# A change to a kernel

A Trainium2 kernel in raw Bass. Each change is traced through the code before it is run; then its result is given, and at the end why.

## The inputs

From the reference program:

~~~python
kernel_name = 'mk_adaln_ffn_d2_seqx_r4_6dad5e'
~~~

The reference program's inputs, by name, type and shape:

~~~text
x: float32 [8, 256, 1024]
itok_B_0_7: int32 [8]
itok_B_0_23: int32 [8]
L0_cond_W: float32 [1024, 1024]
L0_cond_Wr: float32 [8, 1024]
L0_cond_A: float32 [8, 16, 1024]
L0_cond_B: float32 [8, 1024, 16]
L0_ffn_route_w: float32 [8, 1024]
L0_ffn_A: float32 [8, 16, 1024]
L0_ffn_Bw: float32 [8, 1024, 16]
L1_cond_W: float32 [1024, 1024]
L1_cond_b: float32 [1024]
L1_cond_lora_As: float32 [32, 1024, 16]
L1_cond_lora_Bs: float32 [32, 16, 1024]
L1_ffn_W_base: float32 [1024, 1024]
L1_ffn_b_base: float32 [1024]
L1_ffn_W_router: float32 [8, 1024]
L1_ffn_A: float32 [8, 16, 1024]
L1_ffn_B: float32 [8, 1024, 16]
~~~

## The kernel

This version passes the check below. Parts that the changes do not touch are left out, as marked.

~~~python
from contextlib import ExitStack
import concourse.bass as bass
from concourse import mybir
P = 128
F32 = mybir.dt.float32
F32R = mybir.dt.float32r
U32 = mybir.dt.uint32
I32 = mybir.dt.int32
ALU = mybir.AluOpType
ACT = mybir.ActivationFunctionType
NB, TPB, K, E, R, D = 8, 2, 8, 8, 16, 1024
ER = E * R
RC = E + ER
MC = RC + D
ZC = R + RC
DW = 256
SW = (R + MC - DW) // 2
KH = K // 2
Y_OF = [(0, DW - ZC), (DW - ZC, SW), (DW - ZC + SW, SW)]
CHUNKS = [(0, DW - R), (DW - R, SW), (DW - R + SW, SW)]
# ... lines 21 to 26 stand in the diff
    ctx = ExitStack()
    with ctx:
        def sb(name, shape, dt=F32, where=None):
            return (where or ctx).enter_context(nc.sbuf_tensor(name, shape, dt))
        def twin(name, shape, where=None):
            with ExitStack() as landing:
                raw = sb(f"{name}_raw", shape, where=landing)
            return sb(name, shape, F32R, where), raw
        def sem(name):
            return ctx.enter_context(nc.semaphore(name))
        C0hi = sb("C0hi", [P, K, C0C], F32R)
        C0lo, C0raw = twin("C0lo", [P, K, C0C])
        with ExitStack() as adapters:
            b0hi, (b0lo, b0raw) = sb("b0hi", [P, D], F32R, adapters), twin("b0lo", [P, D], adapters)
        BwThi = sb("BwThi", [P, D], F32R)
# ... lines 42 to 48 stand in the diff
            ws_hi.append(sb("ws_hi1", [P, D], F32R, fold))
            ws.append(twin("ws_lo1", [P, D], fold))
        ws_lo = [t for t, _ in ws]
        ybuf = [sb(f"ybuf{i}", [P, D]) for i in range(2)]
        x_raw0 = sb("x_raw0", [P, 2 * D])
        ident = sb("ident", [P, P])
        iota = sb("iota", [P, E])
        ids = sb("ids", [1, 2 * NB], I32)
        lang = sb("lang", [P, NB], I32)
        langf = sb("langf", [P, NB])
# ... lines 59 to 65 stand in the diff
        wzThi, wzTlo = sb("wzThi", [P, P], F32R), sb("wzTlo", [P, P], F32R)
        x_raw1 = sb("x_raw1", [P, 2 * D])
        def gate_tiles(n):
            return dict(lg=sb(f"lg{n}", [P, E]), mx=sb(f"mx{n}", [P, 8]), ix=sb(f"ix{n}", [P, 8], U32),
                        ixf=sb(f"ixf{n}", [P, 2]), ex=sb(f"ex{n}", [P, 1]), den=sb(f"den{n}", [P, 1]),
                        w=sb(f"w{n}", [P, 2]), ga=sb(f"ga{n}", [P, E]), gb=sb(f"gb{n}", [P, E]),
                        g=sb(f"g{n}", [P, E]))
        G0, G1, GT = gate_tiles("c"), gate_tiles("f"), gate_tiles("t")
        w1raw = x_raw1[:, D:2 * D]
        G, G_raw = [], []
        def right_factors(p):
            with ExitStack() as raw:
                G_raw.append(sb(f"G_raw{p}", [P, 7, 2, SW], where=raw))
            G.append(sb(f"G{p}", [P, 7, 2, SW], F32R))
        right_factors(0)
        Mdir = sb("Mdir", [P, 2, K, DW], F32R)
        with ExitStack() as fe:
            fe_keep = [sb("fe_keep_hi", [P, MC], F32R, fe), sb("fe_keep_lo", [P, MC], F32R, fe)]
        with ExitStack() as fold:
            b_acc = sb("b_acc", [P, MC], where=fold)
            with ExitStack() as second_tile:
# ... lines 87 to 93 stand in the diff
            bs_hi_t, (bs_lo_t, bs_place) = sb("bs_hi_t", [P, D], F32R, first), twin("bs_lo_t", [P, D], first)
            with ExitStack() as landing:
                bs_raw = sb("bs_raw", [P, D], where=landing)
            w0s_hi, w0s = sb("w0s_hi", [P, D], F32R, first), twin("w0s_lo", [P, D], first)
        right_factors(1)
        w0_own, w0_ws, w0_bs = (w0s_hi, *w0s), [(ws_hi[i], *ws[i]) for i in range(2)], (bs_hi_t, bs_lo_t, bs_place)
        W0_HOME = [w0_own, w0_ws[0], w0_ws[1], w0_bs, (b0hi, b0lo, b0raw), w0_own, xT_second, w0_ws[1]]
        xT_first = [w0_bs, xT_second]
        with ExitStack() as second:
            Wb_of = [None, None, None]
            for c in (1, 2, 0):
                Wb_of[c] = [sb(f"WbThi{c}", [P, K, CHUNKS[c][1]], F32R, second),
                            *twin(f"WbTlo{c}", [P, K, CHUNKS[c][1]], second)]
# ... lines 107 to 113 stand in the diff
        x_raw = [x_raw0, x_raw1]
        LX, LY = [slot_early[0], slot_late], [slot_u[1], slot_u[0]]
        LZ, LV = slot_early[1], slot_u[2]
        banks = ctx.enter_context(nc.psum_tensor("banks", [P, 8, 512], F32))
        p0, pt = banks[:, 3, :], banks[:, 4, :]
        zd = [banks[:, i, 0:DW] for i in (0, 7)]
        ca, cb, cd, ce = (banks[:, i, 0:SW] for i in (5, 1, 2, 6))
        x1w = banks[:, 0, :]
        pt_h1, pt_hg, pt_wz, pt_wh = (pt[:, P * i:P * (i + 1)] for i in range(4))
        ident_ready = sem("ident_ready")
        gp_step = sem("gp_step")
        memsets_done = sem("memsets_done")
        bias_step = sem("bias_step")
        ids_in, lang_in, bcol_in, bbase_in = sem("ids_in"), sem("lang_in"), sem("bcol_in"), sem("bbase_in")
        r0_in, r0_hi, r0_lo = sem("r0_in"), sem("r0_hi"), sem("r0_lo")
# ... lines 129 to 145 left out
        m_done, m_hi, m_lo = sem("m_done"), sem("m_hi"), sem("m_lo")
# ... lines 147 to 150 left out
        e_in, f_in, as_in = sem("e_in"), sem("f_in"), sem("as_in")
# ... lines 152 to 167 left out
        hs_hi, hs_ready, ths_done, hsT_ready = sem("hs_hi"), sem("hs_ready"), sem("ths_done"), sem("hsT_ready")
        z1_done, wz_ready, twz_done = sem("z1_done"), sem("wz_ready"), sem("twz_done")
        wzT_hi, wzT_lo = sem("wzT_hi"), sem("wzT_lo")
        lora_done, y_act, y_dve = sem("lora_done"), sem("y_act"), sem("y_dve")
# ... lines 172 to 175 left out
        def y_parts(o):
            parts = []
            for c, (y0, n) in enumerate(Y_OF):
                y, end = max(o * P, y0), min((o + 1) * P, y0 + n)
                if y < end:
                    parts.append((c, y - y0 + (RC if c == 0 else 0), y - o * P, end - y))
            return parts
        def split_of(hi, lo, k):
            return rows(hi, k), rows(lo, k)
# ... lines 185 to 187 left out
        def m_psum(par, c):
            n = CHUNKS[c][1]
            at = 512 - n if c == 0 else 0
            return banks[:, M_BANKS[par] + c, at:at + n]
# ... lines 192 to 200 left out
        def direct(which, row):
            return Mdir[:, which, row, R:DW]
# ... lines 203 to 211 left out
        d0w = banks[:, 7, 0:2 * RC]
        def c0_sum_of(g):
            return C0raw[:, 2 * g:2 * g + 2, ER + E:C0C]
        def c0_pair(g, part):
            return banks[:, C0_BANKS[g]:C0_BANKS[g] + 2, part * RC:(part + 1) * RC]
# ... lines 217 to 223 left out
        F_PARTS = [(0, 0, 2), (0, 2, 4), (0, 4, K), *((c, k, k + 2) for c in (1, 2) for k in range(0, K, 2))]
        def f_part(i, which):
            c, k0, k1 = F_PARTS[i]
            return Wb_of[c][which][:, k0:k1, :]
        def a0_part(t):
            return t[:, :, 0:RC]
        def by_batch(t):
            return t[:, :].rearrange("p (n k) -> p k n", k=K)
        def k_first(t):
            return t[:, :].rearrange("p (k n) -> p k n", k=K)
        def half_of(t, h):
            return t[:, h * KH * P:(h + 1) * KH * P]
        def raw_block(raw, i, j):
            return raw[:, i * D + j * KH * P:i * D + (j + 1) * KH * P]
        def left_of(turn):
# ... lines 239 to 244 stand in the diff
            return raw[:, :].rearrange("p (half k c) -> p k half c", half=2, k=K)[:, 2 * g:2 * g + 2]
        def by_half(t):
            return t.rearrange("p (k half c) -> p k half c", k=2, half=2)
        def wait_earlier(eng, s, n):
            if not isinstance(n, int) or n > 0:
                eng.wait_ge(s, n)
        @block.sync
        def _(sp):
            def load(dst, src, s):
                return sp.dma_start(dst, src).then_inc(s, 16)
            def load_f(i):
                c, k0, k1 = F_PARTS[i]
                load(f_part(i, 2), (F0, F1, F2)[c][k0 // 2] if c else F0[:, k0:k1, :], f_raw_in[i])
            def load_wf(i):
                s, k0, k1 = WF_PARTS[i]
# ... lines 260 to 284 left out
            for half in range(2):
                load(x_raw0[:, half * D:(half + 1) * D], xT[0, :, half * D:(half + 1) * D], x0_in[half])
            load_w1(2)
            load(bcol[:, :], b1, bcol_in)
            load(x_raw1[:, 0:D], xT[1, :, 0:D], x2_in[0])
            sp.wait_ge(m_done, m_count(1, 2))
            load_w0(2)
            def store_fe(c):
# ... lines 293 to 295 left out
                sp.dma_start(fe_hi_dram[0:P, s], fe_keep[0][:, s].bitcast(F32)).then_inc(fe_stored, 16)
                sp.dma_start(fe_lo_dram[0:P, s], fe_keep[1][:, s].bitcast(F32)).then_inc(fe_stored, 16)
# ... lines 298 to 302 left out
            load_w0(4)
            store_fe(2)
            sp.wait_ge(c0_used, 1)
            load_w0(5)
            sp.wait_ge(fe_stored, 96)
            load_w0(6)
            sp.wait_ge(c0_used, 3)
            load_w0(7)
            sp.wait_ge(c0_used, 5)
            load(BwTraw[:, :], Bw, bw_in)
            sp.wait_ge(w1_hi, 1)
            sp.wait_ge(w1_lo, 1)
            load_w1(3)
            sp.wait_ge(acc_step, 1)
            load(b_acc[0:1, RC:MC], b_base.rearrange("(a o) -> a o", a=1), bbase_in)
            for s in range(4, K):
# ... lines 319 to 325 stand in the diff
            def load_fb(b):
                for p, src in blocks:
                    sp.dma_start(Fbuf[p:p + R, :].bitcast(F32), src[bass.ds(b * R, R), RC:MC]).then_inc(f_in, 16)
            def load_as(b, guard):
                slot = sp.value_load(ids[0:1, bass.ds(NB + b, 1)], min_val=0, max_val=lora_As.shape[0] - 1)
                src = lora_As[bass.ds(slot, 1), :, :].rearrange("s p (k r) -> p (s k) r", k=K)
                if guard:
                    sp.wait_ge(as_hi, b)
                    sp.wait_ge(as_lo, b)
                sp.dma_start(asraw[:, :, :], src).then_inc(as_in, 16)
            def load_x(b, half, raw):
                load(raw[:, half * D:(half + 1) * D], xT[bass.ds(b, 1), :, half * D:(half + 1) * D]
                     .rearrange("b p c -> p (b c)"), x_in[half])
            load_as(0, False)
            sp.wait_ge(w1_hi, K - 2)
            sp.wait_ge(w1_lo, K - 2)
            load(x_raw1[:, D:2 * D], xT[1, :, D:2 * D], x2_in[1])
            sp.wait_ge(brow_hi, 3)
            sp.wait_ge(brow_lo, 3)
# ... lines 345 to 359 stand in the diff
                def store(half):
                    sp.dma_start(outf[bass.ds(m * P + half * P, P), :], ybuf[half][:, :]).then_inc(y_out[half], 16)
                if not last:
                    load_as(b + 1, True)
                if more_x:
                    sp.wait_ge(s_raw, b * 4 + 4)
                    load_x(b + 2, 0, x_raw[turn])
                if not last:
                    sp.wait_ge(z1_done, m + 2)
                    load_e(b + 1)
                if more_x:
                    sp.wait_ge(s34_lo, b * 2 + 2)
                    load_x(b + 2, 1, x_raw[turn])
                if not last:
                    sp.wait_ge(lora_done, b * 6 + 6)
                    load_fb(b + 1)
# ... lines 376 to 387 left out
                sp.dma_start(rows_of[1][:, early:D], ybuf[1][:, early:D]).then_inc(y_out[1], 16)
                sp.wait_ge(y_dve, b * 3 + 3)
                sp.dma_start(rows_of[0][:, early:D], ybuf[0][:, early:D]).then_inc(y_out[0], 16)
# ... lines 391 to 402 left out
        def _(gp):
            gp.memset(ident[:, :], 0.0).then_inc(gp_step, 1)
            gp.wait_ge(gp_step, 1)
            gp.affine_select(out=ident[:, :], in_=ident[:, :], compare_op=ALU.not_equal, fill=1.0,
                             base=0, pattern=[[-1, P]], channel_multiplier=1).then_inc(ident_ready, 1)
            gp.iota(iota[:, :], pattern=[[1, E]], base=0, channel_multiplier=0,
                    allow_small_or_imprecise_dtypes=True).then_inc(gp_step, 1)
            gp.memset(ones[:, :], 1.0).then_inc(gp_step, 1)
            gp.dma_start(ids[0:1, 0:NB], lang_ids.rearrange("(a b) -> a b", a=1)).then_inc(ids_in, 16)
            gp.dma_start(ids[0:1, NB:2 * NB], slot_ids.rearrange("(a b) -> a b", a=1)).then_inc(ids_in, 16)
            gp.wait_ge(wf_hi, 5)
            gp.dma_start(lang[:, :], lang_ids.rearrange("(a b) -> a b", a=1).broadcast_to([P, NB])).then_inc(lang_in, 16)
            gp.wait_ge(fe_stored, 96)
            gp.memset(b_acc[:, :], 0.0).then_inc(acc_step, 1)
            def sub(out_, a, b):
                return gp.tensor_tensor(out_, a, b, ALU.subtract)
            def xT_lo_part(t, half, raw):
                for h in range(2):
                    gp.wait_ge(xT_hi, t * 2 + h - 1)
                    sub(half_of(xs[1], h), raw_block(raw, half, h), half_of(xs[0], h).bitcast(F32)).then_inc(xT_lo, 1)
            def s_lo_part(q, turn, n):
                left = left_of(turn)[("S3", "S4")[n]]
                gp.wait_ge(s_hi, q * 4 + 3 + n)
                sub(left[:, 1, :], raw_block(x_raw[turn], 1, n), left[:, 0, :].bitcast(F32)).then_inc(s34_lo, 1)
            xT_lo_part(2, 0, x_raw[1])
            gp.wait_ge(m_kept, 4)
            gp.wait_ge(m_done, m_count(K - 1, 1))
            r11, r12, r21, r22 = (m_raw[:, i, :] for i in range(4))
            sub(right_raw(2, T1), r12, r11).then_inc(g2_raw, 1)
            sub(right_raw(2, T3), r22, r12).then_inc(g2_raw, 1)
            gp.wait_ge(g2_raw, 1)
            sub(right_raw(2, T2), r22, right_raw(2, T1)).then_inc(g2_raw, 1)
            gp.wait_ge(g2_raw, 3)
# ... lines 436 to 441 stand in the diff
                    gp.wait_ge(hg_ready, a + 1)
                    xT_lo_part(a + 1, 1, x_raw[1 - turn])
                    gp.wait_ge(hg_ready, a + 2)
                s_lo_part(b, turn, 0)
                s_lo_part(b, turn, 1)
                if has_n:
                    gp.wait_ge(wh_ready, a + 2)
                    xT_lo_part(n, 0, x_raw[turn])
            slot(0, 0, True, True)
            with gp.Fori(0, 2) as i:
                for turn in (1, 0):
                    slot(i * 2 + 2 - turn, turn, True, True)
            slot(NB - 3, 1, True, True)
            slot(NB - 2, 0, True, False)
            slot(NB - 1, 1, False, False)
        @block.scalar
        def _(act):
            def hi_half(done, nth, dst, src, ready):
                act.wait_ge(done, nth)
                act.activation(dst, src, ACT.Copy).then_inc(ready, 1)
            def f_split(i):
                hi_half(f_raw_in[i], 16, f_part(i, 0), f_part(i, 2), f_hi)
            def wf_split(i):
                hi_half(wf_in[i], 16, wf_part(i, ws_hi), wf_part(i, ws_place), wf_hi)
            def w0_split(j):
                hi, _, raw = W0_HOME[j]
                hi_half(w0_in[j], 16, hi[:, :], raw[:, :], w0_hi)
            def x_first(half):
                hi_half(x0_in[half], 16, xT_first[half][0][:, :], x_raw0[:, half * D:(half + 1) * D], xT_hi)
            def w1_split(s):
                hi_half(w1_in, 16 * (s - 1), ws_hi[s % 2][:, :], w1raw, w1_hi)
            def c0_half_part(g):
                hi_half(c0_used, 2 * g + 2, c0_sum_of(g), c0_pair(g, 1), c0_half)
            def c0_part(g):
                hi_half(c0_sum, g + 1, C0hi[:, 2 * g:2 * g + 2, ER + E:C0C], c0_sum_of(g), c0_hi)
            def xT_part(t, half, raw, landed, nth):
                if not isinstance(t, int) or t > 2:
# ... lines 479 to 490 left out
            def hgT_part(t):
                wait_earlier(act, z0_done, t)
                hi_half(thg_done, t + 1, hgThi[:, :], pt_hg, hgT_hi)
            def whT_part(t, half):
                wait_earlier(act, x1w_done, (t - half) * 2)
                hi_half(twh_done, t + 1, whThi[:, half * P:(half + 1) * P], pt_wh, whT_hi)
            def a_part(q, turn, nth):
                name, i, j, free = A_ORDER[nth]
                wait_earlier(act, p_done, q * 7 - 7 + free if not isinstance(q, int) or q > 0 else 0)
                hi_half(x1_sum, q * 4 + (2 if nth < 2 else 4), left_of(turn)[name][:, 0, :],
                        raw_block(x_raw[turn], i, j), a_hi)
            def s_part(q, turn, nth):
                name = ("S1", "S2", "S3", "S4")[nth]
                if nth < 2:
                    wait_earlier(act, p_done, q * 7 - 1 + nth if not isinstance(q, int) or q > 0 else 0)
                elif nth == 2:
                    act.wait_ge(h1_done, q * 2 + 2)
                else:
                    act.wait_ge(p_done, q * 7 + 1)
                j = (1, 1, 0, 1)[nth]
                hi_half(s_raw, q * 4 + (1, 3, 2, 4)[nth], left_of(turn)[name][:, 0, :], raw_block(x_raw[turn], 1, j), s_hi)
            def keep_p1(b):
                act.wait_ge(p_done, b * 7 + 1)
                wait_earlier(act, y_out[0], b * 16)
                y0, n = Y_OF[1]
                act.activation(ybuf[0][:, y0:y0 + n], ca, ACT.Copy).then_inc(p1_kept, 1)
            def y_direct(b, half, nth=None):
                act.wait_ge(lora_done, b * 6 + (nth or 3 * half + 1))
                wait_earlier(act, y_out[half], b * 16)
                y0, n = Y_OF[0]
                act.activation(ybuf[half][:, y0:y0 + n], dir_y(half), ACT.Copy).then_inc(y_act, 1)
            def y_c11(b):
                act.wait_ge(p_done, b * 7 + 5)
# ... lines 524 to 532 stand in the diff
            def as_part(b):
                act.wait_ge(as_in, b * 16 + 16)
                wait_earlier(act, h1_done, b * 2)
                act.activation(Mdir[:, 0, :, 0:R], asraw[:, :, :], ACT.Copy).then_inc(as_hi, 1)
            def keep_fe(c):
                c0, n = CHUNKS[c]
                act.wait_ge(fe_done, c + 1)
                act.activation(fe_keep[0][:, c0:c0 + n], m_psum(0, c), ACT.Copy, scale=2.0).then_inc(fe_hi, 1)
            def keep(out_, src, ready):
                act.activation(out_, src, ACT.Copy).then_inc(ready, 1)
            wf_split(0)
            f_split(0)
            f_split(1)
            wf_split(1)
            wf_split(2)
            wf_split(3)
# ... lines 549 to 552 left out
            hi_half(bs_in, 16 * NB, k_first(bs_hi_t), by_batch(bs_raw), bs_hi)
# ... lines 554 to 558 left out
            hi_half(r0_in, 16, R0Thi, R0raw, r0_hi)
            hi_half(b0_in, 16, b0hi[:, :], b0raw[:, :], b0_hi)
            hi_half(a0_in, 16, a0_part(C0hi), a0_part(C0raw), a0_hi)
# ... lines 562 to 577 left out
            hi_half(d0w_done, 1, D0raw[:, :], d0w[:, RC:2 * RC], d0w_half)
# ... lines 579 to 598 left out
            hi_half(bw_in, 16, BwThi[:, :], BwTraw[:, :], bw_hi)
# ... lines 600 to 661 left out
            def slot(b, turn, has_a, has_n):
                m, a, n, q = b * 2, b * 2 + 2, b * 2 + 4, b + 1
                if not isinstance(b, int) or b > 0:
                    s_part(b, turn, 1)
                if has_a:
                    exp0(a)
                if isinstance(b, int) and b == 0:
                    s_part(b, turn, 1)
                if has_a:
                    if isinstance(b, int) and b == 0:
                        xT_part(a + 1, 1, x_raw[1 - turn], x2_in[1], 16)
                    else:
                        xT_part(a + 1, 1, x_raw[1 - turn], x_in[1], b * 16)
                    hgT_part(a)
                if isinstance(b, int) and b == 0:
# ... lines 677 to 684 stand in the diff
                keep_p1(b)
                s_part(b, turn, 3)
                exp1(m + 1)
                wzT_part(m)
                if has_a:
                    exp0(a + 1)
                    hgT_part(a + 1)
                if has_n:
                    xT_part(n, 0, x_raw[turn], x_in[0], b * 16 + 16)
                y_direct(b, 0)
                wzT_part(m + 1)
                if has_a:
                    whT_part(a + 1, 1)
                    as_part(b + 1)
                    a_part(q, 1 - turn, 0)
# ... lines 700 to 715 left out
        def _(dve):
            def lo(out_, src, hi, scale=1.0):
                return dve.scalar_tensor_tensor(out=out_, in0=src, scalar=scale, in1=hi.bitcast(F32),
                                                op0=ALU.mult, op1=ALU.subtract)
            def lo_in(hi_ready, nth, low, raw, hi, ready, scale=1.0):
                dve.wait_ge(hi_ready, nth)
                lo(low, raw, hi, scale).then_inc(ready, 1)
            def f_split(i):
                lo_in(f_hi, i + 1, f_part(i, 1), f_part(i, 2), f_part(i, 0), f_lo)
            def wf_split(i):
                lo_in(wf_hi, i + 1, wf_part(i, ws_lo), wf_part(i, ws_place), wf_part(i, ws_hi), wf_lo)
            def w0_split(j):
                hi, low, raw = W0_HOME[j]
                lo_in(w0_hi, j + 1, low[:, :], raw[:, :], hi[:, :], w0_lo)
            def x_first(half):
                dve.wait_ge(xT_hi, half + 1)
                lo(xT_first[half][1][:, :], x_raw0[:, half * D:(half + 1) * D], xT_first[half][0][:, :]).then_inc(xT_lo, 1)
            def w1_split(s):
                dve.wait_ge(w1_hi, s - 1)
                lo(ws_lo[s % 2][:, :], w1raw, ws_hi[s % 2][:, :]).then_inc(w1_lo, 1)
# ... lines 736 to 743 stand in the diff
            def c0_part(g):
                k = slice(2 * g, 2 * g + 2)
                lo_in(c0_hi, g + 1, C0lo[:, k, ER + E:C0C], c0_sum_of(g), C0hi[:, k, ER + E:C0C], c0_lo)
            def language_bias():
                dve.wait_ge(lang_in, 16)
                dve.tensor_copy(langf[:, :], lang[:, :]).then_inc(bias_step, 1)
                dve.wait_ge(bias_step, 3)
                dve.wait_ge(gp_step, 2)
                for b in range(NB):
                    dve.tensor_scalar(bias[:, b * E:(b + 1) * E], iota[:, :], langf[:, b:b + 1], LANG_BIAS,
                                      ALU.is_equal, ALU.mult).then_inc(bias_step, 1)
                dve.wait_ge(bias_step, 3 + NB)
            G_STEPS = 8
            def iota_there():
                dve.wait_ge(gp_step, 2)
            def spread(out_, h, g):
                return dve.tensor_tensor(out_.rearrange("p (e r) -> p e r", e=E), h.rearrange("p (e r) -> p e r", e=E),
                                         g[:, :].unsqueeze(2).broadcast_to([P, E, R]), ALU.mult)
# ... lines 762 to 769 left out
            def gates_from(G, logits, t, step, max_ready, exp_ready, meanwhile=None):
                def at(n):
# ... lines 772 to 776 left out
                at(1)
# ... lines 778 to 782 left out
                at(3)
                dve.reciprocal(G["w"][:, 0:1], G["den"][:, :]).then_inc(step, 1)
                at(4)
# ... lines 786 to 788 left out
                at(5)
                dve.tensor_scalar(G["gb"][:, :], iota[:, :], G["ixf"][:, 1:2], G["w"][:, 1:2],
                                  ALU.is_equal, ALU.mult).then_inc(step, 1)
                at(7)
                dve.tensor_tensor(G["g"][:, :], G["ga"][:, :], G["gb"][:, :], ALU.add).then_inc(step, 1)
                at(8)
            def gates1(t, half, meanwhile):
                dve.wait_ge(z1_done, t + 1)
                dve.tensor_copy(G1["lg"][:, :], zd[half][:, R:R + E]).then_inc(lg1_ready, 1)
# ... lines 798 to 801 left out
                spread(wz[:, :], zd[half][:, R + E:ZC], G1["g"]).then_inc(wz_ready, 1)
            def top1(t):
                TOP = 3
                def at(n):
# ... lines 806 to 815 left out
                at(1)
                dve.tensor_copy(GT["ixf"][:, :], GT["ix"][:, 0:2]).then_inc(top_step, 1)
                at(2)
                dve.tensor_scalar(GT["g"][:, :], iota[:, :], GT["ixf"][:, 0:1], GT["mx"][:, 0:1],
                                  ALU.is_equal, ALU.mult).then_inc(top_step, 1)
                at(3)
                wait_earlier(dve, twh_done, t)
                spread(wh[:, :], p0[:, z + E:C0C], GT["g"]).then_inc(wh_ready, 1)
            def hgT_part(t):
                dve.wait_ge(hgT_hi, t + 1)
                lo(hgTlo[:, :], pt_hg, hgThi[:, :]).then_inc(hgT_lo, 1)
            def whT_part(t, half):
                dve.wait_ge(whT_hi, t + 1)
                s = slice(half * P, (half + 1) * P)
                lo(whTlo[:, s], pt_wh, whThi[:, s]).then_inc(whT_lo, 1)
            def wzT_part(t):
                dve.wait_ge(wzT_hi, t + 1)
                lo(wzTlo[:, :], pt_wz, wzThi[:, :]).then_inc(wzT_lo, 1)
# ... lines 834 to 836 left out
            def a_part(q, turn, nth, place=None):
# ... lines 838 to 840 left out
                lo(left[:, 1, :], raw_block(x_raw[turn], i, j), left[:, 0, :]).then_inc(a_lo, 1)
            def s_part(q, turn, nth):
                left = left_of(turn)[("S1", "S2")[nth]]
                dve.wait_ge(s_hi, q * 4 + nth + 1)
                lo(left[:, 1, :], raw_block(x_raw[turn], 1, 1), left[:, 0, :]).then_inc(s12_lo, 1)
# ... lines 846 to 878 left out
            def y_c21(b):
                dve.wait_ge(lora_done, b * 6 + (5 if b < NB - 1 else 4))
                dve.wait_ge(c_kept, b * 3 + 3)
                y0, n = Y_OF[1]
                add_y(1, 1, ce, ybuf[1][:, y0:y0 + n], y_dve)
            def y_c22(b):
                dve.wait_ge(lora_done, b * 6 + (6 if b < NB - 1 else 5))
                if b < NB - 1:
                    dve.wait_ge(y_act, b * 3 + 3)
                y0, n = Y_OF[2]
                add_y(1, 2, cb, ybuf[1][:, y0:y0 + n], y_dve)
            def y_c12(b):
                dve.wait_ge(p_done, b * 7 + 7)
                if b < NB - 1:
                    dve.wait_ge(y_act, b * 3 + 2)
                y0, n = Y_OF[2]
# ... lines 895 to 905 stand in the diff
            def keep_fe(c):
                c0, n = CHUNKS[c]
                dve.wait_ge(fe_hi, c + 1)
                lo(fe_keep[1][:, c0:c0 + n], m_psum(0, c), fe_keep[0][:, c0:c0 + n], 2.0).then_inc(fe_lo, 1)
            def b_times(first, last):
                for nth in range(first, last):
                    k, n = nth // 2, nth % 2
                    for c, (c0, w) in enumerate(CHUNKS):
                        dve.wait_ge(acc_step, 3 * nth + c - 1 if nth else 1)
                        dve.scalar_tensor_tensor(out=b_acc[:, c0:c0 + w], in0=Wb_of[c][n][:, k, :].bitcast(F32),
                                                 scalar=bcol[:, k:k + 1], in1=b_acc[:, c0:c0 + w],
                                                 op0=ALU.mult, op1=ALU.add).then_inc(acc_step, 1)
            def add_ident(s):
                par, row = s % 2, M_ROWS[s]
                parts = y_parts(row)
                dve.wait_ge(m_done, m_count(s, parts[-1][0]))
                for c, at, o0, n in parts:
                    diag = m_psum(par, c)[:, at:at + n]
                    ins = dve.tensor_tensor(diag, diag, ident[:, o0:o0 + n], ALU.add)
                ins.then_inc(m_ident, 1)
            def sub(out_, a, b, ready):
                return dve.tensor_tensor(out_, a, b, ALU.subtract).then_inc(ready, 1)
            def lo_right(p, which, src, ready=None):
                hi, low = right(p, which)
                ins = lo(low, src, hi)
                if ready:
                    ins.then_inc(ready, 1)
            def fold_rows(s):
# ... lines 934 to 939 left out
                lo(direct(1, row), m_psum(par, 0), direct(0, row)).then_inc(m_lo, 1)
# ... lines 941 to 982 left out
            dve.tensor_tensor(D0raw[:, :], d0w[:, 0:RC], D0raw[:, :], ALU.add).then_inc(d0w_sum, 1)
            dve.wait_ge(d0w_hi, 1)
            lo(D0lo[:, :], D0raw[:, :], D0hi[:, :], 2.0).then_inc(d0w_lo, 1)
# ... lines 986 to 1027 left out
            for s in (LAST, K - 1):
                dve.wait_ge(m_hi, m_hi_at(s, 1))
                lo(direct(1, M_ROWS[s]), m_psum(s % 2, 0), direct(0, M_ROWS[s])).then_inc(m_lo, 1)
            as_part(0)
            for c, (c0, n, _) in enumerate(BIAS_PARTS):
# ... lines 1033 to 1036 left out
                lo(b_acc[32:64, c0:c0 + n].bitcast(F32R), bias_psum(c)[32:64, :], b_acc[32:64, c0:c0 + n])\
# ... lines 1038 to 1135 left out
        def _(pe):
# ... lines 1137 to 1144 left out
            def small0(t, left, landed):
                pe.wait_ge(xT_lo, landed)
                for k in range(K):
                    ins = three(p0[:, 0:C0C], left(k), (C0hi[:, k, :], C0lo[:, k, :]),
                                k == 0, k == K - 1, skip_group_check=True)
                ins.then_inc(p0_done, 1)
            def turn_small(s, nth, dst, src, done):
                pe.wait_ge(s, nth)
                pe.transpose(dst, src, ident[:, :]).then_inc(done, 1)
# ... lines 1154 to 1157 left out
            def ffn0(q, g, bank):
                for n in range(2):
                    ins = three(bank[:, n * 2 * P:(n + 1) * 2 * P], split_of(BwThi, BwTlo, 2 * g + n),
                                (whThi[:, :], whTlo[:, :]), n == 0, n == 1, skip_group_check=True)
                ins.then_inc(x1w_done, 1)
            def first_tile(t):
                return lambda k: (rows(xT_first[t][0], k), rows(xT_first[t][1], k))
            def m_steps(par, c, k0, k1):
                for k in range(k0, k1):
                    ins = three(m_psum(par, c), split_of(ws_hi[par], ws_lo[par], k),
                                (Wb_of[c][0][:, k, :], Wb_of[c][1][:, k, :]), k == 0, k == K - 1)
                if k1 == K:
                    ins.then_inc(m_done, 1)
# ... lines 1171 to 1195 left out
            for c in range(3):
                if c == 1:
                    pe.wait_ge(m_lo, m_lo_at(0, 3))
                for k in range(K):
                    ins = three(m_psum(0, c), split_of(bs_hi_t, bs_lo_t, k),
                                (Wb_of[c][0][:, k, :], Wb_of[c][1][:, k, :]), k == 0, k == K - 1)
                ins.then_inc(fe_done, 1)
# ... lines 1203 to 1205 left out
            for j in range(K):
                ins = with_both(d0w, split_of(b0hi, b0lo, j), R0T[:, j, :], j == 0, j == K - 1)
            ins.then_inc(d0w_done, 1)
            for k in range(K):
# ... lines 1210 to 1212 left out
                for j in range(K):
                    ins = with_both(banks[:, C0_BANKS[k // 2] + k % 2, 0:2 * RC], split_of(W0_HOME[k][0], W0_HOME[k][1], j),
                                    R0T[:, j, :], j == 0, j == K - 1)
                ins.then_inc(c0_used, 1)
# ... lines 1217 to 1275 left out
            pe.wait_ge(bias_step, 3)
            def main_tile(k):
                return rows(xs[0], k), rows(xs[1], k)
            def slot(b, turn, has_a, has_n, first=False):
# ... lines 1280 to 1285 left out
                if first:
                    steps = steps[:KH] + [(i, k) for i in (1, 2, 3) for k in range(KH - 1)] + [(i, KH - 1) for i in (1, 2, 3)] + steps[4 * KH:]
                def before(i):
                    if i == 0:
                        wait_earlier(pe, y_act, b * 3 - 1 if not first else 0)
                    elif i == 1:
                        pe.wait_ge(s12_lo, b * 2 + 2)
                        wait_earlier(pe, y_dve, b * 3 if not first else 0)
                        if first:
                            pe.wait_ge(g3_lo, 3)
                    elif i == 2:
                        wait_earlier(pe, y_dve, b * 3 - 1 if not first else 0)
                    elif i == 3:
                        wait_earlier(pe, y_dve, b * 3 - 2 if not first else 0)
# ... lines 1300 to 1307 left out
                def main_to(until):
                    for step in range(done[0], until):
                        if step < 2 * K:
                            half, k = step // K, step % K
                            name = ("A11", "A12", "A21", "A22")[step // KH]
                            if step == 0:
                                pe.wait_ge(a_lo, b * 4 + (2 if first else 3))
                                if first:
                                    pe.wait_ge(m_lo, m_lo_at(K - 1, 1))
                            if step == K:
                                wait_earlier(pe, y_act, b * 3 if not first else 0)
                                pe.wait_ge(a_lo, b * 4 + 4)
                                if first:
                                    pe.wait_ge(g3_lo, 2)
                            ins = three(zd[half][:, :], (rows(left[name][:, 0, :], k % KH), rows(left[name][:, 1, :], k % KH)),
                                        (Mdir[:, 0, k, :], Mdir[:, 1, k, :]), k == 0, k == K - 1, skip_group_check=True)
                            if k == K - 1:
                                ins.then_inc(h1_done, 1)
                        else:
                            i, k = steps[step - 2 * K]
                            name, which, bank, fresh = PRODUCTS[i]
                            if k == 0:
                                before(i)
                            if first and step == 2 * K:
                                pe.wait_ge(g_lo, 8)
                                pe.wait_ge(g2_lo, 7)
                            if first and k == KH - 1:
                                pe.wait_ge(g3_lo, {B11: 1, B22: 2, B21: 3, T2: 4, T4: 5, T1: 6, T3: 7}[which])
                            ins = three(bank, (rows(left[name][:, 0, :], k), rows(left[name][:, 1, :], k)),
                                        right(k, which), fresh and k == 0, k == KH - 1, skip_group_check=True)
                            if k == KH - 1:
                                ins.then_inc(p_done, 1)
                        done[0] = step + 1
                def lora(t, half, part):
                    y0, w = Y_OF[part]
                    y, s = ((dir_y(0), ca, cd), (dir_y(1), ce, cb))[half][part], slice(y0, y0 + w)
                    three(y, (wzThi[:, :], wzTlo[:, :]), (B1Thi[:, s], B1Tlo[:, s]), False, False,
# ... lines 1345 to 1356 stand in the diff
                    pe.wait_ge(x1_sum, b * 4 + 3)
                    small0(a, main_tile, a * 2)
                pe.wait_ge(as_lo, b + 1)
                late = 3 if first else 0
                main_to(14 + late)
                if has_a:
                    turn_small(hg_ready, a + 1, pt_hg, hg[:, :], thg_done)
# ... lines 1364 to 1373 stand in the diff
                    turn_small(wh_ready, a + 1, pt_wh, wh[:, :], twh_done)
                main_to(22 + late)
                if has_a:
                    small0(a + 1, main_tile, a * 2 + 2)
                    pe.wait_ge(whT_lo, a + 1)
                main_to(26 if first else 22 if has_a else 26)
                turn_small(wz_ready, m + 1, pt_wz, wz[:, :], twz_done)
                main_to(34 if first else 30)
                pe.wait_ge(wzT_lo, m + 1)
                if has_a:
                    turn_small(hg_ready, a + 2, pt_hg, hg[:, :], thg_done)
                if has_a and not first:
# ... lines 1386 to 1392 stand in the diff
                lora(m, 0, 1)
                pe.wait_ge(c_kept, b * 3 + 2)
                lora(m, 0, 2)
                if first:
                    add_lora0(a + 1)
                turn_small(wz_ready, m + 2, pt_wz, wz[:, :], twz_done)
                main_to(37 if first else 36)
                pe.wait_ge(wzT_lo, m + 2)
                main_to(39 if first else 36)
                if has_a:
                    turn_small(wh_ready, a + 2, pt_wh, wh[:, :], twh_done)
                main_to(41 if first else 38)
                if has_a:
                    pe.wait_ge(whT_lo, a + 2)
                    for g in range(4):
# ... lines 1408 to 1412 left out
                        main_to((42, 43, 44, 44)[g] if first else (39, 40, 42, 43)[g])
# ... lines 1414 to 1417 left out
                main_to(44 if has_a else 42)
                pe.wait_ge(c_kept, b * 3 + 3)
                lora(m + 1, 1, 2)
                if not has_a:
                    main_to(44)
                    lora(m + 1, 1, 0)
            slot(0, 0, True, True, first=True)
# ... lines 1425 to 1433 left out
def kernel(**inputs):
# ... lines 1435 to 1442 left out
    def by_er(t):
        return t.transpose(0, 2, 1).reshape(ER, D)
    ffn1 = by_c(_np.concatenate([W_router, A1.reshape(ER, D), Wb]))
    f0, f1, f2 = (ffn1[:, :, c0:c0 + n] for c0, n in CHUNKS)
    laid = dict(
        xT=x.reshape(NB, TPB, P, K, P).transpose(0, 4, 1, 3, 2).reshape(NB, P, TPB * D),
        lang_ids=lang_ids, slot_ids=slot_ids, W0=W0.reshape(K, P, K, P).transpose(2, 1, 0, 3).reshape(K, P, D),
        R0=by_c(_np.concatenate([route_w, A0f.reshape(ER, D)])),
        A0=by_c(_np.concatenate([A0c.reshape(ER, D), Wr0])),
        B0=B0.reshape(E, K, P, R).transpose(2, 1, 0, 3).reshape(P, D),
        Bw=by_er(Bw),
        W1=W1.reshape(K, P, K, P).transpose(2, 1, 0, 3).reshape(K, P, D),
        b1=b1.reshape(K, P).T,
        lora_As=lora_As.reshape(-1, K, P, R).transpose(0, 2, 1, 3).reshape(-1, P, K * R),
        lora_Bs=lora_Bs.reshape(-1, R, K, P).transpose(0, 3, 1, 2).reshape(-1, P, R * K),
# ... lines 1458 to 1472 left out
~~~

## The check

Each version is built for the chip and then run in the instruction-level simulator with its race detector on. The run must end, and the outputs must be finite and agree with the reference within bounds. A version can fail by a data race, a semaphore race, a deadlock, NaN or inf, wrong values, a read of memory that it has not written, or a refusal by the build. The simulator fills memory that was never written with NaN and refuses most reads of bytes that still belong to an earlier tile.

## Change 1, to the kernel above

~~~diff
--- before.py
+++ after.py
@@ -21,6 +21,7 @@
 def adaln_ffn(nc, xT, lang_ids, slot_ids, W0, R0, A0, B0, Bw, W1, b1, lora_As, lora_Bs, F0, F1, F2, b_base, B1, out):
     C0C = ER + E + RC
     LANG_BIAS = 5.0
+    HP = P // 2
     outf = out.rearrange("b s d -> (b s) d")
     fe_hi_dram = nc.dram_tensor("fe_hi_dram", (P + 1, MC), F32, kind="Internal").ap()
     fe_lo_dram = nc.dram_tensor("fe_lo_dram", (P + 1, MC), F32, kind="Internal").ap()
@@ -42,7 +43,7 @@
         BwTlo, BwTraw = twin("BwTlo", [P, D])
         D0hi = sb("D0hi", [P, RC], F32R)
         D0lo, D0raw = twin("D0lo", [P, RC])
-        Ebuf = sb("Ebuf", [96, RC], F32R)
+        Ebuf = sb("Ebuf", [P, RC], F32R)
         asraw = sb("asraw", [P, K, R])
         ws_hi, ws = [sb("ws_hi0", [P, D], F32R)], [twin("ws_lo0", [P, D])]
         with ExitStack() as fold:
@@ -59,7 +60,7 @@
         bias = sb("bias", [P, NB * E])
         bcol = sb("bcol", [P, K])
         ones = sb("ones", [P, P])
-        hs = sb("hs", [P, 96], F32R)
+        hs = sb("hs", [P, P], F32R)
         hg, wh, wz = sb("hg", [P, ER]), sb("wh", [P, ER]), sb("wz", [P, ER])
         hgThi, hgTlo = sb("hgThi", [P, P], F32R), sb("hgTlo", [P, P], F32R)
         whThi, whTlo = sb("whThi", [P, 2 * P], F32R), sb("whTlo", [P, 2 * P], F32R)
@@ -87,7 +88,7 @@
                 xT_second = [sb("xT_second_hi", [P, D], F32R, second_tile), *twin("xT_second_lo", [P, D], second_tile)]
             m_raw = sb("m_raw", [P, 4, SW], where=fold)
         slot_u = [sb(f"left{i}", [P, 2, KH * P], F32R) for i in range(3)]
-        hsT = [sb(f"hsT{i}", [96, P], F32R) for i in range(2)]
+        hsT = [sb(f"hsT{i}", [P, P], F32R) for i in range(2)]
         with ExitStack() as first:
             R0T, R0raw = twin("R0T", [P, K, 2 * RC], first)
             R0Thi, R0Tlo, R0raw = R0T[:, :, 0:RC], R0T[:, :, RC:2 * RC], R0raw[:, :, RC:2 * RC]
@@ -107,7 +108,7 @@
         B1Thi, (B1Tlo, B1raw) = ws_hi[0], ws[0]
         right_factors(2)
         right_factors(3)
-        Fbuf = sb("Fbuf", [96, D], F32R)
+        Fbuf = sb("Fbuf", [P, D], F32R)
         slot_late = sb("left3", [P, 2, KH * P], F32R)
         xs = [sb("xThi", [P, D], F32R), sb("xTlo", [P, D], F32R)]
         slot_early = [sb(f"left{i}", [P, 2, KH * P], F32R) for i in (4, 5)]
@@ -239,6 +240,10 @@
             return dict(A11=LX[turn], A21=LY[turn], A12=LZ, A22=LV,
                         S1=LY[1 - turn], S2=LX[1 - turn], S3=LY[turn], S4=LX[turn])
         A_ORDER = [("A11", 0, 0, 2), ("A21", 1, 0, 4), ("A12", 0, 1, 5), ("A22", 1, 1, 3)]
+        def hs_of(half):
+            return hs[:, half * HP:half * HP + 2 * (R + 1)], hs[:, half * HP + 2 * (R + 1):half * HP + 3 * R + 2]
+        def hs_rows(t, half):
+            return t[half * HP:(half + 1) * HP]
         def dir_y(half):
             return zd[half][:, ZC:DW]
         def raw_quarter(raw, g):
@@ -319,7 +324,9 @@
                 sp.wait_ge(w1_hi, s - 2)
                 sp.wait_ge(w1_lo, s - 2)
                 load_w1(s)
-            blocks = [(0, fe_hi_dram), (32, fe_lo_dram), (64, fe_hi_dram)]
+            blocks = [(half * HP + at, src) for half in range(2)
+                      for at, src in ((0, fe_hi_dram), (R + 1, fe_lo_dram), (2 * (R + 1), fe_hi_dram))]
+            bias_rows = [blocks[i] for i in (0, 1, 3, 4)]
             def load_e(b):
                 for p, src in blocks:
                     sp.dma_start(Ebuf[p:p + R, :].bitcast(F32), src[bass.ds(b * R, R), 0:RC]).then_inc(e_in, 16)
@@ -345,15 +352,15 @@
             sp.dma_start(fe_hi_dram[P:P + 1, :], b_acc[0:1, :]).then_inc(fe_stored, 16)
             sp.dma_start(fe_lo_dram[P:P + 1, :], b_acc[32:33, :]).then_inc(fe_stored, 16)
             sp.wait_ge(fe_stored, 128)
-            sp.wait_ge(memsets_done, 2)
+            sp.wait_ge(memsets_done, 1)
             load_e(0)
-            for p, src in blocks[0:2]:
+            for p, src in bias_rows:
                 sp.dma_start(Ebuf[p + R:p + R + 1, :].bitcast(F32), src[P:P + 1, 0:RC]).then_inc(e_in, 16)
             sp.wait_ge(m_done, m_count(LAST, 2))
             load(B1raw[:, :], B1, b1_in)
-            sp.wait_ge(memsets_done, 3)
+            sp.wait_ge(memsets_done, 2)
             load_fb(0)
-            for p, src in blocks[0:2]:
+            for p, src in bias_rows:
                 sp.dma_start(Fbuf[p + R:p + R + 1, :].bitcast(F32), src[P:P + 1, RC:MC]).then_inc(f_in, 16)
             def slot_dmas(b, turn, last, more_x):
                 m = b * 2
@@ -436,6 +443,9 @@
             sub(right_raw(2, T4), r21, right_raw(2, T2)).then_inc(g2_raw, 1)
             gp.wait_ge(m_done, 3 * K)
             gp.memset(Fbuf[:, :].bitcast(F32), 0.0).then_inc(memsets_done, 1)
+            for half in range(2):
+                gp.wait_ge(memsets_done, 2 + half)
+                gp.memset(hs_rows(hsT[half], 1 - half)[:, :].bitcast(F32), 0.0).then_inc(memsets_done, 1)
             def slot(b, turn, has_a, has_n):
                 a, n = b * 2 + 2, b * 2 + 4
                 if has_a:
@@ -524,9 +534,9 @@
                 act.wait_ge(c_kept, b * 3 + 3)
                 y0, n = Y_OF[1]
                 act.activation(ybuf[0][:, y0:y0 + n], ca, ACT.Copy).then_inc(y_act, 1)
-            def hsT_part(t, half):
-                wait_earlier(act, lora_done, t * 3 - 3 if not isinstance(t, int) or t > 1 else 0)
-                hi_half(ths_done, t + 1, hsT[half][:, :], pt_h1[0:96, :], hsT_ready)
+            def hsT_part(b, half):
+                wait_earlier(act, lora_done, b * 6 - 3 + 3 * half if not isinstance(b, int) or b > 0 else 0)
+                hi_half(ths_done, b + 1, hs_rows(hsT[half], half)[:, :], hs_rows(pt_h1, half), hsT_ready)
             def wzT_part(t):
                 wait_earlier(act, lora_done, t * 3)
                 hi_half(twz_done, t + 1, wzThi[:, :], pt_wz, wzT_hi)
@@ -677,8 +687,8 @@
                     act.wait_ge(b1_in, 16)
                     act.activation(B1Thi[:, :], B1raw[:, :], ACT.Copy, scale=2.0).then_inc(b1_hi, 1)
                 s_part(b, turn, 2)
-                hsT_part(m, 0)
-                hsT_part(m + 1, 1)
+                for half in range(2):
+                    hsT_part(b, half)
                 if has_a:
                     whT_part(a, 0)
                 exp1(m)
@@ -736,8 +746,11 @@
             dve.memset(hs[:, :].bitcast(F32), 0.0).then_inc(bias_step, 1)
             dve.memset(Ebuf[:, :].bitcast(F32), 0.0).then_inc(memsets_done, 1)
             dve.wait_ge(bias_step, 1)
-            dve.memset(hs[:, R:R + 1].bitcast(F32), 1.0).then_inc(memsets_done, 1)
-            dve.memset(hs[:, 32 + R:32 + R + 1].bitcast(F32), 1.0).then_inc(bias_step, 1)
+            for half in range(2):
+                for i in range(2):
+                    at = half * HP + i * (R + 1) + R
+                    ins = dve.memset(hs[:, at:at + 1].bitcast(F32), 1.0)
+            ins.then_inc(bias_step, 1)
             def c0_add(g):
                 dve.wait_ge(c0_half, g + 1)
                 dve.tensor_tensor(c0_sum_of(g), c0_pair(g, 0), c0_sum_of(g), ALU.add).then_inc(c0_sum, 1)
@@ -895,11 +908,12 @@
                 add_y(0, 2, cd, ybuf[0][:, y0:y0 + n], y_dve)
             def hs_part(t, half):
                 dve.wait_ge(h1_done, t + 1)
-                wait_earlier(dve, ths_done, t)
-                dve.tensor_copy(hs[:, 0:64].rearrange("p (b c) -> p b c", b=2)[:, :, 0:R],
+                wait_earlier(dve, ths_done, t // 2)
+                twice, rest = hs_of(half)
+                dve.tensor_copy(twice.rearrange("p (b c) -> p b c", b=2)[:, :, 0:R],
                                 zd[half][:, 0:R].unsqueeze(1).broadcast_to([P, 2, R])).then_inc(hs_hi, 1)
                 dve.wait_ge(hs_hi, t + 1)
-                lo(hs[:, 64:64 + R], zd[half][:, 0:R], hs[:, 0:R]).then_inc(hs_ready, 1)
+                lo(rest, zd[half][:, 0:R], twice[:, 0:R]).then_inc(hs_ready, 1)
             def as_part(b):
                 dve.wait_ge(as_hi, b + 1)
                 lo(Mdir[:, 1, :, 0:R], asraw[:, :, :], Mdir[:, 0, :, 0:R]).then_inc(as_lo, 1)
@@ -1345,12 +1359,14 @@
                           skip_group_check=True)
                     pe.matmul(y, hsT[half][:, :], Fbuf[:, s], start=False, stop=True, skip_group_check=True)\
                       .then_inc(lora_done, 1)
-                def turn_hs(t):
-                    pe.wait_ge(hs_ready, t + 1)
-                    pe.transpose(pt_h1[0:96, :], hs[:, :].bitcast(F32), ident[:, :]).then_inc(ths_done, 1)
+                def turn_hs():
+                    pe.wait_ge(hs_ready, m + 2)
+                    pe.transpose(pt_h1, hs[:, :].bitcast(F32), ident[:, :]).then_inc(ths_done, 1)
                 def adapter(t, half):
                     pe.wait_ge(hsT_ready, t + 1)
-                    pe.wait_ge(e_in, b * 48 + 48 + 32)
+                    pe.wait_ge(e_in, b * 96 + 96 + 64)
+                    if first:
+                        pe.wait_ge(memsets_done, 4)
                     pe.matmul(zd[half][:, R:ZC], hsT[half][:, :], Ebuf[:, :], start=False, stop=True,
                               skip_group_check=True).then_inc(z1_done, 1)
                 if has_a:
@@ -1364,10 +1380,10 @@
                 main_to(17 + late)
                 if has_a:
                     add_lora0(a)
-                turn_hs(m)
-                main_to(19 + late)
+                main_to(18 + late)
+                turn_hs()
+                main_to(20 + late)
                 adapter(m, 0)
-                turn_hs(m + 1)
                 main_to(21 + late)
                 adapter(m + 1, 1)
                 if has_a:
@@ -1386,7 +1402,7 @@
                     main_to(32)
                     add_lora0(a + 1)
                 main_to(34)
-                pe.wait_ge(f_in, b * 48 + 48 + 32)
+                pe.wait_ge(f_in, b * 96 + 96 + 64)
                 if first:
                     pe.wait_ge(b1_lo, 1)
                 lora(m, 0, 0)
~~~

### Trace

1. The diff, in order.
 - `HP = 64`.
 - `Ebuf`, `hsT` and `Fbuf` go from 96 to 128 partitions. `hs` goes from 96 to 128 columns.
 - New helpers `hs_of` and `hs_rows`.
 - SP: six `blocks` and four `bias_rows`, with thresholds on `memsets_done` of 1 and 2.
 - Pool: two memsets of `hsT` halves, taking `memsets_done` to 3 and 4.
 - ACT: `hsT_part(b, half)` reads one half of `pt_h1` (bank 4).
 - DVE: four ones-columns with one `bias_step` increment, and a new `hs_part` layout with a wait on `ths_done` of `t // 2`.
 - PE: one `turn_hs` per slot, `e_in`/`f_in` at 96 per slot plus 64, a wait on `memsets_done` 4, and moved `main_to` bounds.

2. Layout, R=16. `hs_of(0)` gives columns 0:34 and 34:50; `hs_of(1)` gives 64:98 and 98:114. The 34 columns split as 2×17, and 0:16 of each takes the hi value. The ones-columns are `half * HP + i * (R + 1) + R` = 16, 33, 80, 97. Blocks start at 0, 17, 34, 64, 81, 98 with hi, lo, hi. Bias rows are `p + R` = 16 (hi), 33 (lo), 80, 97. Each half gives hi·Fhi + hi·Flo + lo·Fhi + bias hi + bias lo. The product is the old one, and no DMA row overlaps another.

3. Are all 128 contracted rows written? `Ebuf` and `Fbuf` are memset whole before their loads. `hs` is memset whole, so the transpose defines all 128 rows of `pt_h1`. `hsT[0]` takes rows 0:64 from ACT and 64:128 from Pool; `hsT[1]` is the reverse. The zero halves cancel the duplicate blocks. PE waits `memsets_done` 4 in the first slot before both adapters. This closes.

4. `memsets_done` counts. DVE's `Ebuf` memset gives 1, Pool's `Fbuf` memset gives 2, and then Pool waits 2→3 and 3→4. Could Pool's `Fbuf` increment meet SP's wait for 1 first? It follows `gp.wait_ge(m_done, 3 * K)`. Those matmuls need DVE low halves. Whether all of those are queued behind the `Ebuf` memset rests partly on omitted lines, but the DVE queue is strict FIFO by the Trainium skill's PSUM page, and the last m steps need late DVE work. SP's wait for 2 needs both; the `hsT` increments come only after both. No ambiguity appears.

5. `bias_step`. The zero memset gives 1, the last ones-memset 2 and the language copy 3, so `wait_ge(bias_step, 3)` still holds. Three ones-memsets carry no increment. They follow the zero memset's wait, are disjoint, and precede an incremented instruction on the same FIFO queue; PE waits `bias_step` 3 before any slot. `add_ident` signals only its last write in the same fashion. Closed.

6. Does the early Pool memset of `hsT` hit memory another tile still uses? SW=460 and MC=1160.
 - From the scope base, `b_acc` takes 4640 bytes, then `xT_second` hi 4640..8736 and lo 8736..12832. `m_raw` reuses 4640..12000.
 - `slot_u` takes 0..12288, `hsT[0]` 12288..12800 and `hsT[1]` 12800..13312. Both `hsT` tiles overlie the tail of `xT_second_lo`, which `small0` on `xT_first` reads.
 - Pool has earlier passed `gp.wait_ge(m_kept, 4)`. Those increments mark `m_raw`, whose bytes overlie both `xT_second` tiles and so can be filled only after those reads. `small0` signals `p0_done` only on its last matmul, so that ordering covers the k=7 row beyond byte 12000 too. The exact wait is in omitted lines, but the overlap requires it.
 - The `fe_keep` bytes end at 9280 and do not reach `hsT`. The `first` tiles begin above 13312.
 The memset is ordered.

7. Slot 0 hand-off. DVE's `hs_part(0)` and `hs_part(1)` skip `ths_done`. `turn_hs` waits `hs_ready` 2. ACT waits `ths_done` 1 twice and raises `hsT_ready` to 1 and 2. The adapters wait for 1 and 2. Slot 3: tiles 6 and 7 wait `ths_done` 3, the transpose waits `hs_ready` 8, ACT waits `ths_done` 4, and the `lora_done` waits are 15 and 18, the old `t*3-3` values. Slot 7: tiles 14 and 15 wait `ths_done` 7, ACT waits 8, and the `lora_done` waits are 39 and 42.

8. Is `t // 2` legal on a register expression? DVE code tests `if b < NB - 1` in `y_c21` and `y_c12`, which points to Python integers there. ACT, which tests `isinstance(b, int)`, received a form without division. The DVE loop itself is left out.

9. Step positions. `turn_hs` now needs both first-half products, and h1 is complete at step 15. Later slots run 17, 18, transpose, 20, adapter, 21, adapter, 22. The first runs 20, 21, transpose, 23, adapter, 24, adapter, 25. All are monotone.
 In the first slot `main_to(21)` now includes step 20, which is (1,0), so `before(1)` waits `s12_lo` 2 and `g3_lo` 3 before the transpose. Can these depend on it? Only ACT's `hsT_part` waits on `ths_done` at this point. Formerly its second call needed a transpose behind step 20, and the two calls are adjacent, so those values never came from ACT work after them. No cycle there.

10. Could DVE run `gates1(m)` before `hs_part(m + 1)`? `gates1` waits `z1_done` m+1, which now comes after `hs_ready` m+2. That would be a cycle. The old ACT order put `exp1(m)` after both `hsT_part` calls, so `hs_part(m+1)` already preceded the exp-dependent part of `gates1(m)`. Only placement inside `meanwhile` would break. The DVE slot is left out; this stays a residual risk.

11. Bank 4. All four transposes share it. PE issues no other transpose between `turn_hs` and `adapter(m+1, 1)`, which waits for ACT's second read. The next write, `pt_wh`, follows that. Adapters write banks 0 and 7 while ACT may still read bank 4. DVE has finished both `zd` reads by `hs_ready` m+2. No collision follows.

12. Refills. `e_in`: 160 for b=0, 448 for b=3 and 832 for b=7, matching six DMAs per slot and four bias rows. `load_e(b+1)` waits `z1_done` m+2. `f_in` has the same counts and waits `lora_done` 6b+6.

13. Space. Per-partition widths of `Ebuf`, `hsT` and `Fbuf` do not change; only `hs` grows, by 128 bytes. Permanent tiles:
 - up to `asraw` 27744, and with `ws0`, `ybuf`, `x_raw0` 52320;
 - small tiles, `x_raw1` and gates bring 68776;
 - `G0` 94536, `Mdir` 110920, `slot_u` and `hsT` 124232;
 - `G1` to `G3` 201512, `Fbuf` 205608, `left3` 209704, `xs` 217896, early slots 226088.
 The `second` scope peaks at 149992+74240=224232. Padding of the small gate tiles adds a few hundred bytes. Against 229376 active bytes this fits; the old total was already above 208 KiB, so that reserve cannot be the bound applied.

14. Operands. The Pool memsets are SBUF, starting at partitions 0 or 64. The ACT copy keeps partitions 64:128 on both sides with 4-byte data. The full 128×128 fp32 transpose goes to one bank. All are legal.

15. Forecast: a pass. The riskiest new access is Pool's memset of `hsT` over old `xT_second` bytes, closed by `gp.wait_ge(m_kept, 4)` with `m_done` 3K. The main residual doubt is the unseen DVE slot order, then `t // 2`.

Verdict before the run: it passes the check (chance of passing: 82 in 100).

### Result

The version passed the check. It also gave the right result on a Trainium2 chip.

## Why change 1 passed

A near version failed with a data race:

~~~text
RaceCondition: Serialization hazard (Pool instruction with Q7 core 4 writing SBUF partitions 64-79 then Pool instruction with Q7 core 0 writing SBUF partitions 64-79): the earlier instruction is Pool instruction #20 and engine Pool is only synchronized with Pool instructions through #18 when the current instruction issues; two Q7 cores both reading, or both writing, the same 16 SBUF partitions at the same time can corrupt data and hang the Pool engine (seen on trn2 hardware). Make the Pool engine wait for the earlier instruction's completion before it issues the current one.
Earlier instruction:
[cut]
~~~

From that version to this one:

~~~diff
--- before.py
+++ after.py
@@ -445,4 +445,5 @@
             gp.memset(Fbuf[:, :].bitcast(F32), 0.0).then_inc(memsets_done, 1)
             for half in range(2):
+                gp.wait_ge(memsets_done, 2 + half)
                 gp.memset(hs_rows(hsT[half], 1 - half)[:, :].bitcast(F32), 0.0).then_inc(memsets_done, 1)
             def slot(b, turn, has_a, has_n):
~~~

The tightest new place is the Pool queue. `gp.memset(Fbuf[:, :]...)` covers 128 partitions from 0, so core 4 writes 64-79. `hs_rows(hsT[0], 1)` starts at partition 64, and Pool cores count from the operand's start, so core 0 writes 64-79 there. The tiles differ, but the 16 partitions are the same.

The GPSIMD page says a Pool instruction's completion does not hold back the next one. The message gives the deciding rule: two cores both writing the same 16 partitions at once can corrupt data and hang the engine, so Pool must wait for the earlier completion.

`gp.wait_ge(memsets_done, 2 + half)` supplies this. With `half` 0 it waits for 2, reached only when both the `Ebuf` and `Fbuf` memsets are done. With `half` 1 it waits for 3, so the offset memset is finished before Pool returns to operands starting at partition 0, such as the full-width `sub` calls in `slot`.

The near version lacks only this wait and was refused with core 4, then core 0, on 64-79. The instruction text is cut, but the printed code fixes the pair. Only the `hsT[0]` memset starts at 64, so it is the later one. The last Pool wait on Pool's own work, `gp.wait_ge(g2_raw, 3)`, covers the subtractions up to `T2` (#18), which leaves the `T4` subtraction as #19 and the `Fbuf` memset as #20. The old kernel had no Pool memset starting at 64 here. The passing version also ran correctly on the chip; no chip run of the near version is given.

The trace in hindsight. The forecast was right, but the trace missed the decisive hazard. Step 4 read the two Pool waits only as semaphore counts, step 14 noted starts at "partitions 0 or 64" without mapping cores, and step 15 named the `xT_second` overlap as the riskiest access. Steps 4, 6, 8 and 10 rested partly on left-out lines: DVE queue order, the `m_kept` wait, the DVE loop and the place of `hs_part`; step 13 guessed the padding. The result settles that the build accepts `t // 2` and the space, and that the run shows no deadlock from step 10.

To carry over. When a change adds a Pool instruction whose operand starts at another partition, map its cores from that start and compare them with neighbouring Pool instructions, even on different tiles. Where two cores meet on the same 16 partitions, look for a Pool wait on the earlier completion.
